# A change to a kernel

A Trainium2 kernel in raw Bass. Each change is traced through the code before it is run; then its result is given, and at the end why.

## The inputs

From the reference program:

~~~python
kernel_name = 'mk_gnn_preln_d2_gnn_r8_9b3e1d'
~~~

The reference program's inputs, by name, type and shape:

~~~text
x: float32 [6250, 64]
src: int32 [206250]
dst: int32 [206250]
edge_attr_64: float32 [206250, 64]
edge_weight: float32 [206250]
node_vec: float32 [6250]
node_vec1: float32 [6250, 1]
node_vec1_n2: float32 [6250, 1]
L0_gnn_gate_w1: float32 [4, 64, 128]
L0_gnn_gate_w2: float32 [4, 1, 64]
L0_gnn_msg_w1: float32 [4, 128, 128]
L0_gnn_msg_w2: float32 [4, 64, 128]
L1_gnn_prob_w: float32 [1, 64]
L1_gnn_review_score_w: float32 [1, 64]
L1_gnn_review_w: float32 [64, 64]
~~~

## The kernel

This version passes the check below. Parts that the changes do not touch are left out, as marked.

~~~python
import concourse.bass as bass
import numpy as np
from concourse import mybir
from contextlib import ExitStack
F32, F32R, I32 = mybir.dt.float32, mybir.dt.float32r, mybir.dt.int32
ALU = mybir.AluOpType
ACT = mybir.ActivationFunctionType
AX = mybir.AxisListType
P = 128
N = 6250
D = 64
E = 206250
H = 4
NT = -(-N // P)
NP = NT * P
ROWS = NP + P
T = 4
# ... lines 18 to 24 stand in the diff
NK = 6
NL = 3
CH = 7
NCH = NT // CH
SLOPE = 0.2
EPS = 1e-5
ZW = ROWS * W0 // P // 5
HID = NK * P
WT = HID + 4
assert NT % CH == 0 and NB >= 12 and ROWS * W0 % (P * 5) == 0
def gnn(nc, x, src, dst, src_rows, dst_rows, dst_all, edge_attr, edge_weight, node_vec, node_vec1, node_vec1_n2,
        w1, gate_w2, msg_w2, prob_w, score_w, review_w, out):
    ctx = ExitStack()
    with ctx:
        def sb(name, shape, dt=F32):
            return ctx.enter_context(nc.sbuf_tensor(name, shape, dt))
        def pb(name, shape):
            return ctx.enter_context(nc.psum_tensor(name, shape, F32))
        def sem(name):
            return ctx.enter_context(nc.semaphore(name))
# ... lines 45 to 49 left out
        src_table = dram("src_table", [NP, D + 1])
        window_table = dram("window_table", [ROWS, 2, WT])
        sums0 = [dram(f"sums0_{t}", [ROWS, W0]) for t in range(T)]
        sums1 = [dram(f"sums1_{t}", [ROWS, W1]) for t in range(T)]
        parts = [sb(f"parts{j}", [P, T, CH, W0]) for j in range(2)]
# ... lines 55 to 57 left out
        centered = sb("centered", [P, NT, D])
# ... lines 59 to 64 left out
        ident = sb("ident", [P, P])
        spare = sb("spare", [P, 1])
        before = sb("before", [P, P])
# ... lines 68 to 72 left out
        dst_all_sb = parts[1][:, :, :, :].rearrange("p a t w -> p (a t w)")[:, ZW:ZW + NB * T].bitcast(I32)
# ... lines 74 to 76 left out
        offset = sb("offset", [P, NB * T])
# ... lines 78 to 80 left out
        w1_dst = sb("w1_dst", [D, HID])
        columns = sb("columns", [P, WIN])
        h_T = [sb(f"h_T{j}", [D, P]) for j in range(2)]
        table_row = [parts[0][:, :, :, :].rearrange("p a t w -> p (a t w)")[:, 2 * j * WT:2 * (j + 1) * WT]
# ... lines 85 to 90 left out
        src_sb = [sb(f"src_sb{j}", [P, T], I32) for j in range(2)]
        gather_sb = [sb(f"gather_sb{j}", [P, T], I32) for j in range(2)]
        dst_sb = [sb(f"dst_sb{j}", [P, T], I32) for j in range(2)]
        key_rows = [sb(f"key_rows{j}", [P, T, P], I32) for j in range(2)]
        equal = [sb(f"equal{j}", [P, T, P]) for j in range(2)]
        earlier = sb("earlier", [P, T, P])
        earlier_max = sb("earlier_max", [P, T])
        target = [sb(f"target{j}", [P, T], I32) for j in range(2)]
        ends = [sb(f"ends{j}", [P, T, W1 + 1]) for j in range(2)]
        ends_T = [sb(f"ends_T{j}", [P, B]) for j in range(2)]
# ... lines 101 to 103 left out
        scaled = [sb(f"scaled{j}", [P, B]) for j in range(NL)]
        hidden = [sb(f"hidden{k}", [P, B]) for k in range(NK)]
# ... lines 106 to 112 left out
        feat = [sb(f"feat{j}", [P, T, D]) for j in range(2)]
        attn = [sb(f"attn{j}", [P, T]) for j in range(2)]
        ends1 = [sb(f"ends1_{j}", [P, T, D + 1]) for j in range(2)]
        products = hidden[4][:, :].rearrange("p (a t d) -> p a t d", a=2, d=D)
        dots = sb("dots", [P, 2, T])
        gates = sb("gates", [P, 2, T])
# ... lines 119 to 126 stand in the diff
        feat_T = beta[0:D, :, :, :].rearrange("p t h d -> p (t h d)")[:, 0:CH * P].rearrange("d (t p) -> d t p", p=P)
        ps_T = pb("ps_T", [P, B])
        ps_hidden = [pb(f"ps_hidden{j}", [P, B]) for j in range(NL)]
        ps_beta = [pb(f"ps_beta{j}", [P, B]) for j in range(2)]
        ps_alpha = pb("ps_alpha", [P, B])
        ps_sum = pb("ps_sum", [P, B])
# ... lines 133 to 137 left out
        step = sem("step")
# ... lines 139 to 142 left out
        gather_in = [sem(f"gather_in{j}") for j in range(2)]
        gathered = [sem(f"gathered{j}") for j in range(2)]
# ... lines 145 to 157 left out
        dup_step = sem("dup_step")
# ... lines 159 to 163 left out
        part_free = sem("part_free")
        edge_in1 = [sem(f"edge_in1_{j}") for j in range(2)]
        gathered1 = [sem(f"gathered1_{j}") for j in range(2)]
        dot_step = sem("dot_step")
        gates_ready = sem("gates_ready")
        terms1_step = sem("terms1_step")
        dup_step1 = sem("dup_step1")
        summed1_done = sem("summed1_done")
        summed1_ready = sem("summed1_ready")
# ... lines 173 to 178 stand in the diff
        chunk_out = sem("chunk_out")
        stored = sem("stored")
        fits_step = sem("fits_step")
        firsts_ready = sem("firsts_ready")
# ... lines 183 to 189 left out
        h_turned = sem("h_turned")
        h_T_ready = sem("h_T_ready")
        projected = sem("projected")
        high_ready = sem("high_ready")
        low_ready = sem("low_ready")
        tail_ready = sem("tail_ready")
        row_out = [sem(f"row_out{j}") for j in range(2)]
        pads_out = sem("pads_out")
        window_in = [sem(f"window_in{j}") for j in range(2)]
        ends_high_ready = sem("ends_high_ready")
        ends_low_ready = sem("ends_low_ready")
# ... lines 201 to 207 stand in the diff
            if not (isinstance(value, int) and value <= 0):
                eng.wait_ge(s, value)
        def blocks(eng, body, tail=2):
            body(0, 0, 0)
# ... lines 212 to 217 left out
        def fours(eng, body):
            for m in range(4):
                body(m, 0, m)
            with eng.Fori(1, NB // 4 - 1) as i:
                for m in range(4):
                    body(4 * i + m, i, m)
            for m in range(4):
# ... lines 225 to 230 stand in the diff
            return isinstance(b, int) and b >= NB - 2
        def settle(eng):
# ... lines 233 to 238 stand in the diff
            eng.wait_ge(fits_ready, 1)
            return eng.value_load(fits_sb[0:1, 0:1], min_val=0, max_val=1)
        def window_start(eng, b):
            return eng.value_load(first_node[0:1, bass.ds(b, 1)], min_val=0, max_val=N)
        block = ctx.enter_context(nc.Block())
        @block.sync
        def _(sp):
            sp.dma_start(x_sb[:, :, :], nodes(x)).then_inc(loaded, 16)
# ... lines 247 to 251 left out
            sp.dma_start(dots_w[:, 0, :], prob_w.broadcast_to([P, D])).then_inc(loaded, 16)
            sp.dma_start(dots_w[:, 1, :], score_w.broadcast_to([P, D])).then_inc(loaded, 16)
            sp.dma_start(review_w_sb[:, :], review_w).then_inc(loaded, 16)
            sp.dma_start(w1_dst[:, :], w1[D:P, :]).then_inc(loaded, 16)
            sp.dma_start(dst_all_sb, dst_all).then_inc(loaded, 16)
# ... lines 257 to 262 left out
            def load0(b, half, j):
                if not (isinstance(b, int) and b < 2):
                    sp.wait_ge(dup_step, 4 * (b - 1))
                    settle(sp)
                    sp.wait_ge(gathered[j], 128 * half)
                    settle(sp)
                sp.dma_start(src_sb[j][:, :], src[bass.ds(b, 1)]).then_inc(edge_in[j], 16)
                sp.dma_start(dst_sb[j][:, :], dst[bass.ds(b, 1)]).then_inc(edge_in[j], 16)
# ... lines 271 to 280 stand in the diff
                    sp.wait_ge(hot_T_ready, b - 1)
                    settle(sp)
                sp.dma_start(src_sb[j][:, :], src[bass.ds(b, 1)]).then_inc(edge_in[j], 16)
                sp.dma_start(key_rows[j][:, :, :],
                             src_rows[bass.ds(b, 1)].broadcast_to([P, T, P])).then_inc(edge_in[j], 16)
                sp.dma_start(dst_rows_sb[j][D:P, :, :],
                             dst_rows[bass.ds(b, 1)].broadcast_to([P - D, T, P])).then_inc(edge_in[j], 16)
                if not early(b):
                    sp.wait_ge(hidden_done, NK * (b - 1))
                    settle(sp)
                first = window_start(sp, b)
                for a in range(2):
                    at = D + a * WIN0
                    sp.dma_start(window[j][at:at + WIN0, :].bitcast(F32),
# ... lines 295 to 300 stand in the diff
                    j = t % 2
                    sp.wait_ge(high_ready, 2 * t + 2)
                    sp.wait_ge(low_ready, 2 * t + 2)
                    sp.wait_ge(tail_ready, t + 1)
                    sp.dma_start(window_table[0:NP].rearrange("(p t) a w -> p t a w", p=P)[:, t, :, :],
                                 table_row[j].bitcast(F32)).then_inc(row_out[j], 16)
                sp.wait_ge(pads_out, 16)
                sp.wait_ge(row_out[0], 16 * ((NT + 1) // 2))
                sp.wait_ge(row_out[1], 16 * (NT // 2))
                blocks(sp, load0_windows)
            with sp.Else():
                blocks(sp, load0)
            for c in range(NCH):
# ... lines 314 to 321 left out
            def load1(b, half, j):
                if isinstance(b, int) and b < 2:
                    sp.wait_ge(dup_step, 4 * NB)
                    sp.wait_ge(gathered[j], 128 * (NB // 2))
                else:
                    sp.wait_ge(dup_step1, 4 * (b - 1))
                    settle(sp)
                    sp.wait_ge(gathered1[j], 64 * half)
                    settle(sp)
                    sp.wait_ge(terms1_step, 4 * (b - 1))
                    settle(sp)
                sp.dma_start(src_sb[j][:, :], src[bass.ds(b, 1)]).then_inc(edge_in1[j], 16)
                sp.dma_start(dst_sb[j][:, :], dst[bass.ds(b, 1)]).then_inc(edge_in1[j], 16)
                sp.dma_start(key_rows[j][:, :, :],
                             dst_rows[bass.ds(b, 1)].broadcast_to([P, T, P])).then_inc(edge_in1[j], 16)
# ... lines 337 to 367 stand in the diff
        @block.gpsimd
        def _(pool):
            nc.gpsimd.memset(ident[:, :], 0.0).then_inc(made, 1)
            nc.gpsimd.iota(spare[:, :], pattern=[[0, 1]], base=NP, channel_multiplier=1,
                           allow_small_or_imprecise_dtypes=True).then_inc(made, 1)
            pool.wait_ge(made, 2)
            nc.gpsimd.affine_select(out=ident[:, :], in_=ident[:, :], compare_op=ALU.not_equal, fill=1.0,
                                    base=0, pattern=[[-1, P]], channel_multiplier=1).then_inc(made, 1)
            nc.gpsimd.tensor_copy(before[:, :], spare[:, 0:1].broadcast_to([P, P])).then_inc(made, 1)
# ... lines 377 to 379 left out
            nc.gpsimd.iota(node_sb[:, :], pattern=[[1, NT]], base=0, channel_multiplier=NT,
                           allow_small_or_imprecise_dtypes=True).then_inc(made, 1)
            nc.gpsimd.iota(columns[:, :], pattern=[[1, WIN]], base=0, channel_multiplier=0,
                           allow_small_or_imprecise_dtypes=True).then_inc(made, 1)
            def gather0(b, half, j):
# ... lines 385 to 389 left out
                for t in range(T):
                    pool.indirect_dma_start(
                        out=ends[j][:, t, 0:D], out_offset=None, in_=row_table,
                        in_offset=bass.IndirectOffsetOnAxis(ap=src_sb[j][:, t:t + 1], axis=0)).then_inc(gathered[j], 16)
                    pool.indirect_dma_start(
                        out=ends[j][:, t, D:2 * D + 1], out_offset=None, in_=col_table,
                        in_offset=bass.IndirectOffsetOnAxis(ap=dst_sb[j][:, t:t + 1], axis=0)).then_inc(gathered[j], 16)
# ... lines 397 to 411 left out
            def gather_tile(b, half, j, t):
# ... lines 413 to 417 left out
                pool.indirect_dma_start(
                    out=ends[j][:, t, 0:2 * D], out_offset=None, in_=twice_table,
                    in_offset=bass.IndirectOffsetOnAxis(ap=gather_sb[j][:, t:t + 1], axis=0)).then_inc(gathered[j], 16)
# ... lines 421 to 425 left out
            fit = fits(pool)
# ... lines 427 to 448 left out
            def gather1(b, half, j):
# ... lines 450 to 452 left out
                settle(pool)
                for t in range(T):
                    pool.indirect_dma_start(
                        out=ends1[j][:, t, :], out_offset=None, in_=src_table,
                        in_offset=bass.IndirectOffsetOnAxis(ap=src_sb[j][:, t:t + 1], axis=0)).then_inc(gathered1[j], 16)
            def scatter1(b, half, j):
                pool.wait_ge(dup_step1, 4 * b + 4)
                pool.wait_ge(summed1_ready, b + 1)
                for t in range(T):
                    wait(pool, scattered1[t], 16 * b)
                    settle(pool)
                    pool.indirect_dma_start(
                        out=sums1[t], out_offset=bass.IndirectOffsetOnAxis(ap=target[j][:, t:t + 1], axis=0),
                        in_=summed1[j][:, t, :], in_offset=None, compute_op=ALU.add).then_inc(scattered1[t], 16)
            def edges1(b, half, j):
# ... lines 468 to 502 stand in the diff
                gather1(1, 0, 1)
                blocks(pool, edges1)
# ... lines 505 to 514 stand in the diff
            for t in range(T):
                flat = sums0[t].rearrange("(p a) w -> p (a w)", p=P)
                for k in range(5):
                    act.dma_start(flat[:, k * ZW:(k + 1) * ZW], zeros).then_inc(zeroed, 16)
                act.dma_start(sums1[t].rearrange("(p a) w -> p a w", p=P),
                              zeros[:, 0:W1].unsqueeze(1).broadcast_to([P, ROWS // P, W1])).then_inc(zeroed, 16)
            act.wait_ge(sqrt_in, 1)
            nc.scalar.activation(stat[:, 2, :], stat[:, 1, :], ACT.Sqrt).then_inc(sqrt_out, 1)
            act.wait_ge(step, STEPS_TABLE0)
            act.dma_start(nodes(row_table), table_sb[:, :, 0:D]).then_inc(tables, 16)
            act.dma_start(nodes(col_table), table_sb[:, :, :]).then_inc(tables, 16)
            for a in range(2):
                act.dma_start(nodes(twice_table)[:, :, a * D:(a + 1) * D], table_sb[:, :, 0:D]).then_inc(tables, 16)
# ... lines 528 to 605 left out
            fit = fits(act)
            with act.If(fit):
                act.wait_ge(loaded, 16 * LOADS)
# ... lines 609 to 626 stand in the diff
                blocks(act, edges0_windows)
                scale_beta(NB - 1, 0)
                scale_beta(NB - 1, 1)
                for t in range(T):
                    copy_sum(NB - 1, t)
            with act.Else():
# ... lines 633 to 639 left out
            act.wait_ge(step, STEPS_TABLE1)
            act.dma_start(nodes(src_table), table_sb[:, :, :]).then_inc(tables, 16)
            def copy_sum1(b, j):
                act.wait_ge(summed1_done, b + 1)
                if not (isinstance(b, int) and b < 2):
                    for t in range(T):
                        act.wait_ge(scattered1[t], 16 * (b - 1))
                nc.scalar.activation(summed1[j][:, :, :].rearrange("p t w -> p (t w)"), ps_beta[j][:, :],
                                     ACT.Copy).then_inc(summed1_ready, 1)
            def edges1(b, half, j):
                act.wait_ge(dot_step, 4 * b + 4)
                wait(act, terms1_step, 4 * b)
                nc.scalar.activation(gates[:, :, :].rearrange("p a t -> p (a t)"),
                                     dots[:, :, :].rearrange("p a t -> p (a t)"), ACT.Sigmoid).then_inc(gates_ready, 1)
                if not (isinstance(b, int) and b == 0):
                    copy_sum1(b - 1, 1 - j)
            def edges1_windows(b, quad, m):
                act.wait_ge(dot_step, 4 * b + 4)
# ... lines 658 to 672 stand in the diff
            for c in range(NCH):
                act.wait_ge(feat_T_done, c + 1)
                wait(act, review_done, c)
                nc.scalar.activation(feat_T[:, 0:4, :].rearrange("d t p -> d (t p)"), ps_hidden[0][0:D, :],
                                     ACT.Copy).then_inc(feat_T_ready, 1)
                nc.scalar.activation(feat_T[:, 4:CH, :].rearrange("d t p -> d (t p)"), ps_hidden[1][0:D, 0:(CH - 4) * P],
                                     ACT.Copy).then_inc(feat_T_ready, 1)
        @block.vector
        def _(dve):
            def link(ins):
                LAYER0_STEPS[0] += 1
                ins.then_inc(step, 1)
                dve.wait_ge(step, LAYER0_STEPS[0])
# ... lines 686 to 796 left out
            def edges0_windows(b, half, j):
# ... lines 798 to 818 left out
                nc.vector.tensor_tensor(terms0[j][:, :, H * D:H * D + H], alpha_exp[:, :, :],
                                        ps_alpha[:, T * H:T * H + 2 * T].rearrange("p (t a) -> p t a", a=2)[:, :, 0:1]
                                        .broadcast_to([P, T, H]), ALU.mult).then_inc(weight_ready, 1)
                rectify_chunk(b, 5)
                dve.wait_ge(dup_step, 4 * b + 1)
                nc.vector.tensor_tensor(earlier[:, :, :], equal[j][:, :, :],
                                        before[:, :].unsqueeze(1).broadcast_to([P, T, P]), ALU.mult).then_inc(dup_step, 1)
                dve.wait_ge(dup_step, 4 * b + 2)
                nc.vector.tensor_reduce(out=earlier_max[:, :], in_=earlier[:, :, :], axis=AX.X,
                                        op=ALU.max).then_inc(dup_step, 1)
                dve.wait_ge(dup_step, 4 * b + 3)
                if not early(b):
                    for t in range(T):
                        dve.wait_ge(scattered[t], 16 * (b - 1))
                nc.vector.tensor_tensor(target[j][:, :], earlier_max[:, :], src_sb[j][:, :], ALU.max).then_inc(dup_step, 1)
                if not is_last(b):
# ... lines 835 to 841 stand in the diff
            dve.wait_ge(firsts_spread, 1)
# ... lines 843 to 851 stand in the diff
                nc.vector.tensor_reduce(out=reach[:, 2 + k:3 + k], in_=o, axis=AX.X, op=ALU.min).then_inc(fits_step, 1)
            dve.wait_ge(fits_step, 8)
            nc.vector.tensor_scalar(reach[:, 4:5], reach[:, 0:1], float(WIN - WIN0), None, ALU.add).then_inc(fits_step, 1)
            nc.vector.tensor_scalar(reach[:, 5:7], reach[:, 2:4], -1.0, float(WIN - 1), ALU.mult, ALU.add).then_inc(fits_step, 1)
            nc.vector.tensor_copy(reach[:, 7:8], reach[:, 1:2]).then_inc(fits_step, 1)
            dve.wait_ge(fits_step, 11)
            nc.vector.tensor_reduce(out=reach[:, 0:1], in_=reach[:, 4:8], axis=AX.X, op=ALU.max).then_inc(reach_ready, 1)
            dve.wait_ge(reach_turned, 1)
            nc.vector.tensor_reduce(out=first_dst[0:1, 0:1], in_=ps_sum[0:1, 0:P], axis=AX.X,
                                    op=ALU.max).then_inc(fits_step, 1)
            dve.wait_ge(fits_step, 12)
            nc.vector.tensor_scalar(fits_sb[:, :], first_dst[0:1, 0:1], float(WIN - 1), None,
                                    ALU.is_le).then_inc(fits_ready, 1)
            fit = fits(dve)
            with dve.If(fit):
# ... lines 867 to 869 left out
                nc.vector.tensor_copy(tails[:, :, :, 0], node_sb[:, :].unsqueeze(2).broadcast_to([P, NT, 2])).then_inc(tail_step, 1)
                nc.vector.tensor_copy(tails[:, :, 0, 2], pos_high[:, :].bitcast(F32)).then_inc(tail_step, 1)
                nc.vector.tensor_tensor(tails[:, :, 1, 2], pos_sb[:, :], pos_high[:, :].bitcast(F32),
                                        ALU.subtract).then_inc(tail_step, 1)
                dve.wait_ge(w_high_ready, 3)
                nc.vector.tensor_tensor(w1_split[D:P, :], w1_src[D:P, :], w1_split[D:P, :].bitcast(F32),
                                        ALU.subtract).then_inc(w_low_ready, 1)
                for t in range(NT):
# ... lines 878 to 884 stand in the diff
                rectify_chunk(0, 0)
                rectify_chunk(0, 1)
                blocks(dve, edges0_windows)
# ... lines 888 to 890 left out
            with dve.Else():
# ... lines 892 to 896 left out
            for c in range(NCH):
                q = parts[c % 2]
# ... lines 899 to 907 left out
                for t in range(CH):
                    last = nc.vector.tensor_tensor(q[:, 1, t, 0:H * D].rearrange("p (h d) -> p h d", h=H),
# ... lines 910 to 912 left out
                for t in range(CH):
                    last = nc.vector.tensor_reduce(out=mean[:, t, :], in_=q[:, 1, t, 0:H * D].rearrange("p (h d) -> p d h", h=H),
                                                   axis=AX.X, op=ALU.add)
# ... lines 916 to 924 left out
            def edges1(b, half, j):
# ... lines 926 to 944 left out
                for a in range(2):
                    dve.wait_ge(dot_step, 4 * b + 1 + a)
                    nc.vector.tensor_reduce(out=dots[:, a, :], in_=products[:, a, :, :], axis=AX.X,
                                            op=ALU.add).then_inc(dot_step, 1)
                find_targets(b, j, dst_sb, dup_step1, before_equal, before_target)
                dve.wait_ge(gates_ready, b + 1)
                nc.vector.tensor_tensor(feat_gate[:, :], gates[:, 1, :], attn[j][:, :], ALU.mult).then_inc(terms1_step, 1)
                dve.wait_ge(gathered1[j], 64 * (half + 1))
                if not (isinstance(b, int) and b < 2):
                    dve.wait_ge(summed1_done, b - 1)
                nc.vector.tensor_tensor(terms1[j][:, :, 0:D], ends1[j][:, :, 0:D],
                                        gates[:, 0, :].unsqueeze(2).broadcast_to([P, T, D]), ALU.mult).then_inc(terms1_step, 1)
                dve.wait_ge(terms1_step, 4 * b + 2)
                nc.vector.tensor_tensor(feat_gate[:, :].unsqueeze(2), feat_gate[:, :].unsqueeze(2),
                                        ends1[j][:, :, D:D + 1], ALU.mult).then_inc(terms1_step, 1)
# ... lines 960 to 971 stand in the diff
                for a in range(2):
# ... lines 973 to 1013 stand in the diff
                pe.wait_ge(gathered[j], 128 * (half + 1))
                wait(pe, ends_ready, b)
                for t in range(T):
                    last = nc.tensor.transpose(ps_T[:, t * P:(t + 1) * P], ends[j][:, t, 0:2 * D], ident[:, :])
                last.then_inc(transposed, 1)
            def first_product(b, k, j):
                if k == 0:
                    pe.wait_ge(ends_ready, b + 1)
                wait(pe, hidden_ready, NK * b + k + 1 - NL)
                nc.tensor.matmul(ps_hidden[k % NL][:, :], w1_sb[:, k * P:(k + 1) * P], ends_T[j][:, :],
                                 start=True, stop=True).then_inc(hidden_done, 1)
            def turn_src(b, half, j):
                pe.wait_ge(gathered[j], 64 * (half + 1))
                wait(pe, ends_low_ready, b)
                settle(pe)
                for t in range(T):
                    last = nc.tensor.transpose(ps_T[:, t * P:(t + 1) * P],
# ... lines 1031 to 1047 left out
            def second_product(b, k):
# ... lines 1049 to 1053 left out
                for t in range(T):
# ... lines 1055 to 1059 left out
                    last = nc.tensor.matmul(o, hidden[k][:, t * P:(t + 1) * P], w, start=True, stop=True)
# ... lines 1061 to 1119 left out
            pe.wait_ge(loaded, 16 * LOADS)
            pe.wait_ge(fits_step, 1)
            pe.wait_ge(firsts_ready, 1)
            nc.tensor.matmul(ps_sum[:, 0:NB], ones[:, :], first_dst[:, :], start=True,
# ... lines 1124 to 1140 stand in the diff
                first_product_windows(0, 1, 0, 0)
                blocks(pe, edges0_windows)
                for t in range(T):
                    sum_tile(NB - 1, t, 1)
            with pe.Else():
# ... lines 1146 to 1149 left out
            def edges1(b, half, j):
                pe.wait_ge(terms1_step, 4 * b + 4)
                pe.wait_ge(dup_step1, 4 * b + 1)
                if isinstance(b, int) and b < 2:
                    pe.wait_ge(beta_ready, 2 * NB)
                else:
                    pe.wait_ge(summed1_ready, b - 1)
                for t in range(T):
                    last = nc.tensor.matmul(ps_beta[j][:, t * W1:(t + 1) * W1], equal[j][:, t, :], terms1[j][:, t, :],
# ... lines 1159 to 1197 stand in the diff
    from concourse.bass_utils import run_bass_kernel_spmd
    def padded(a, n, value=0):
        a = np.asarray(a)
        return np.concatenate([a, np.full((n - a.shape[0],) + a.shape[1:], value, a.dtype)])
    src, dst = padded(src, EP, N), padded(dst, EP, N)
    first = np.concatenate([np.asarray(L0_gnn_gate_w1).reshape(2 * P, P), np.asarray(L0_gnn_msg_w1).reshape(4 * P, P)])
    arrays = {
        "x": padded(x, NP),
        "src": src.reshape(NB, P, T), "dst": dst.reshape(NB, P, T),
        "src_rows": src.reshape(NB, P, T).transpose(0, 2, 1), "dst_rows": dst.reshape(NB, P, T).transpose(0, 2, 1),
        "dst_all": dst.reshape(NB, P, T).transpose(1, 0, 2).reshape(P, NB * T),
        "edge_attr": padded(edge_attr_64, EP).reshape(NB, P, T, D),
        "edge_weight": padded(edge_weight, EP).reshape(NB, P, T),
        "node_vec": padded(node_vec, NP, 1).reshape(P, NT),
        "node_vec1": padded(node_vec1, NP).reshape(P, NT),
# ... lines 1213 to 1226 left out
~~~

## The check

Each version is built for the chip and then run in the instruction-level simulator with its race detector on. The run must end, and the outputs must be finite and agree with the reference within bounds. A version can fail by a data race, a semaphore race, a deadlock, NaN or inf, wrong values, a read of memory that it has not written, or a refusal by the build. The simulator fills memory that was never written with NaN and refuses most reads of bytes that still belong to an earlier tile.

## Change 1, to the kernel above

~~~diff
--- before.py
+++ after.py
@@ -18,7 +18,7 @@
 B = T * P
 NB = 4 * -(-E // (4 * B))
 WIN0 = 32
-WIN = 64
+WIN = 128
 EP = NB * B
 W0 = H * D + H + 1
 W1 = 2 * D
@@ -119,8 +119,13 @@
         feat_gate = sb("feat_gate", [P, T])
         terms1 = [hidden[j][:, :].rearrange("p (t w) -> p t w", w=W1) for j in range(2)]
         summed1 = [hidden[2 + j][:, :].rearrange("p (t w) -> p t w", w=W1) for j in range(2)]
-        hot = [sb(f"hot{j}", [P, T, WIN]) for j in range(2)]
-        window_sum = [sb(f"window_sum{w}", [WIN, W1]) for w in range(2)]
+        ends1_windows = ends1 + [ends[j][:, :, 0:D + 1] for j in range(2)]
+        feat_windows = feat + [ends_T[j][:, 0:T * D].rearrange("p (t d) -> p t d", d=D) for j in range(2)]
+        terms1_windows = [hidden[m][:, :].rearrange("p (t w) -> p t w", w=W1) for m in range(4)]
+        attn_windows = attn + [sb(f"attn{j}", [P, T]) for j in range(2, 4)]
+        src_windows = src_sb + gather_sb
+        hot = equal
+        window_sum = sb("window_sum", [WIN, W1])
         inverse = sb("inverse", [P, CH, H])
         empty = sb("empty", [P, CH])
         mean = beta_scaled[:, 0:CH * D].rearrange("p (t d) -> p t d", d=D)
@@ -173,6 +178,8 @@
         scattered1 = [sem(f"scattered1_{t}") for t in range(T)]
         part_in1 = [sem(f"part_in1_{j}") for j in range(2)]
         part_sum1 = sem("part_sum1")
+        copies_added = sem("copies_added")
+        mean_step = sem("mean_step")
         feat_T_done = sem("feat_T_done")
         feat_T_ready = sem("feat_T_ready")
         review_done = sem("review_done")
@@ -201,7 +208,9 @@
         hot_T_ready = sem("hot_T_ready")
         hot_ready = sem("hot_ready")
         window_copied = sem("window_copied")
-        window_added = [sem(f"window_added{w}") for w in range(2)]
+        edge_in1w = [sem(f"edge_in1w{m}") for m in range(4)]
+        gathered1w = [sem(f"gathered1w{m}") for m in range(4)]
+        window_added = sem("window_added")
         sums1_landed = sem("sums1_landed")
         settled = sem("settled")
         def wait(eng, s, value):
@@ -225,6 +234,8 @@
                 body(NB - 4 + m, NB // 4 - 1, m)
         def early(b):
             return isinstance(b, int) and b < 2
+        def first_four(b):
+            return isinstance(b, int) and b < 4
         def is_last(b):
             return isinstance(b, int) and b == NB - 1
         def is_last_two(b):
@@ -233,6 +244,8 @@
             eng.sem_inc(settled, 1)
         def nodes(dram_ap):
             return dram_ap.rearrange("(p t) w -> p t w", p=P)
+        def project_bank(t, k):
+            return (ps_hidden if t % 2 == 0 else ps_beta)[k]
         LAYER0_STEPS = [0]
         LOADS = 13 + H
         def fits(eng):
@@ -271,10 +284,10 @@
                 sp.dma_start(key_rows[j][:, :, :],
                              src_rows[bass.ds(b, 1)].broadcast_to([P, T, P])).then_inc(edge_in[j], 16)
             def load0_windows(b, half, j):
-                if not early(b):
-                    sp.wait_ge(gathered[j], 64 * half)
+                if not is_last_two(b):
+                    sp.wait_ge(gathered[j], 64 * (half + 1))
                     settle(sp)
-                sp.dma_start(gather_sb[j][:, :], src[bass.ds(b, 1)]).then_inc(gather_in[j], 16)
+                    sp.dma_start(gather_sb[j][:, :], src[bass.ds(b + 2, 1)]).then_inc(gather_in[j], 16)
                 if not early(b):
                     sp.wait_ge(dup_step, 4 * (b - 1))
                     settle(sp)
@@ -295,6 +308,8 @@
                                  window_table[bass.ds(first, WIN0), a, :]).then_inc(window_in[j], 16)
             fit = fits(sp)
             with sp.If(fit):
+                for b in range(2):
+                    sp.dma_start(gather_sb[b][:, :], src[b:b + 1]).then_inc(gather_in[b], 16)
                 sp.wait_ge(zeros_set, 1)
                 sp.dma_start(window_table[NP:NP + P].rearrange("n a w -> n (a w)"), zeros[:, 0:2 * WT]).then_inc(pads_out, 16)
                 for t in range(NT):
@@ -337,31 +352,37 @@
                 sp.dma_start(feat[j][:, :, :], edge_attr[bass.ds(b, 1)]).then_inc(edge_in1[j], 16)
                 sp.dma_start(attn[j][:, :], edge_weight[bass.ds(b, 1)]).then_inc(edge_in1[j], 16)
             def load1_windows(b, quad, m):
-                j, half = m % 2, 2 * quad + m // 2
-                if early(b):
-                    sp.wait_ge(gathered[j], 64 * (NB // 2))
+                if first_four(b):
+                    sp.wait_ge(gathered[0], 64 * (NB // 2))
+                    sp.wait_ge(gathered[1], 64 * (NB // 2))
+                    sp.wait_ge(dup_step, 4 * NB)
                 else:
-                    sp.wait_ge(gathered1[j], 64 * half)
+                    sp.wait_ge(gathered1w[m], 64 * quad)
                     settle(sp)
-                    sp.wait_ge(terms1_step, 4 * (b - 1))
+                    sp.wait_ge(terms1_step, 4 * (b - 3))
                     settle(sp)
-                sp.dma_start(src_sb[j][:, :], src[bass.ds(b, 1)]).then_inc(edge_in1[j], 16)
-                sp.dma_start(feat[j][:, :, :], edge_attr[bass.ds(b, 1)]).then_inc(edge_in1[j], 16)
-                sp.dma_start(attn[j][:, :], edge_weight[bass.ds(b, 1)]).then_inc(edge_in1[j], 16)
+                sp.dma_start(src_windows[m][:, :], src[bass.ds(b, 1)]).then_inc(edge_in1w[m], 16)
+                sp.dma_start(feat_windows[m][:, :, :], edge_attr[bass.ds(b, 1)]).then_inc(edge_in1w[m], 16)
+                sp.dma_start(attn_windows[m][:, :], edge_weight[bass.ds(b, 1)]).then_inc(edge_in1w[m], 16)
             with sp.If(fit):
                 fours(sp, load1_windows)
             with sp.Else():
                 blocks(sp, load1)
-            for c in range(NCH):
-                if c == 0:
-                    sp.wait_ge(sums1_landed, 1)
-                if c < 2:
-                    sp.wait_ge(part_free, NCH)
-                else:
-                    sp.wait_ge(part_free, NCH + c - 1)
-                for t in range(T):
-                    sp.dma_start(parts[c % 2][:, t, :, 0:W1],
-                                 nodes(sums1[t][0:NP, :])[:, c * CH:(c + 1) * CH, :]).then_inc(part_in1[c % 2], 16)
+            def read_sums1(copies):
+                for c in range(NCH):
+                    if c == 0:
+                        sp.wait_ge(sums1_landed, 1)
+                    if c < 2:
+                        sp.wait_ge(part_free, NCH)
+                    else:
+                        sp.wait_ge(part_free, NCH + c - 1)
+                    for t in range(copies):
+                        sp.dma_start(parts[c % 2][:, t, :, 0:W1],
+                                     nodes(sums1[t][0:NP, :])[:, c * CH:(c + 1) * CH, :]).then_inc(part_in1[c % 2], 16)
+            with sp.If(fit):
+                read_sums1(1)
+            with sp.Else():
+                read_sums1(T)
             sp.wait_ge(chunk_out, NCH)
             sp.dma_start(nodes(out), x_sb[:, :, :]).then_inc(stored, 16)
             sp.wait_ge(stored, 16)
@@ -468,35 +489,33 @@
                 if not is_last_two(b):
                     gather1(b + 2, half + 1, j)
                 scatter1(b, half, j)
-            def gather1_windows(b, half, j):
-                pool.wait_ge(edge_in1[j], 48 * (half + 1))
-                if not early(b):
-                    pool.wait_ge(terms1_step, 4 * (b - 1))
+            def gather1_windows(b, quad, m):
+                pool.wait_ge(edge_in1w[m], 48 * (quad + 1))
+                if not first_four(b):
+                    pool.wait_ge(terms1_step, 4 * (b - 3))
                 settle(pool)
                 for t in range(T):
                     pool.indirect_dma_start(
-                        out=ends1[j][:, t, :], out_offset=None, in_=src_table,
-                        in_offset=bass.IndirectOffsetOnAxis(ap=src_sb[j][:, t:t + 1], axis=0)).then_inc(gathered1[j], 16)
+                        out=ends1_windows[m][:, t, :], out_offset=None, in_=src_table,
+                        in_offset=bass.IndirectOffsetOnAxis(ap=src_windows[m][:, t:t + 1], axis=0)).then_inc(gathered1w[m], 16)
+            def add_window(quad):
+                first = window_start(pool, 4 * quad)
+                pool.wait_ge(window_copied, quad + 1)
+                settle(pool)
+                if not (isinstance(quad, int) and quad == 0):
+                    pool.wait_ge(window_added, 16 * quad)
+                    settle(pool)
+                pool.dma_start(sums1[0][bass.ds(first, WIN), :], window_sum[:, :],
+                               accum_op=ALU.add).then_inc(window_added, 16)
             def edges1_windows(b, quad, m):
-                if not is_last_two(b):
-                    gather1_windows(b + 2, 2 * quad + m // 2 + 1, m % 2)
-                if m % 2:
-                    w = m // 2
-                    first = window_start(pool, b - 1)
-                    pool.wait_ge(window_copied, 2 * quad + w + 1)
-                    settle(pool)
-                    if not (isinstance(quad, int) and quad == 0):
-                        pool.wait_ge(window_added[w], 16 * quad)
-                        settle(pool)
-                    pool.dma_start(sums1[w][bass.ds(first, WIN), :], window_sum[w][:, :],
-                                   accum_op=ALU.add).then_inc(window_added[w], 16)
+                gather1_windows(b, quad, m)
+                if m == 2 and not first_four(b):
+                    add_window(quad - 1)
             pool.wait_ge(tables, 80)
             with pool.If(fit):
-                gather1_windows(0, 0, 0)
-                gather1_windows(1, 0, 1)
                 fours(pool, edges1_windows)
-                for w in range(2):
-                    pool.wait_ge(window_added[w], 16 * (NB // 4))
+                add_window(NB // 4 - 1)
+                pool.wait_ge(window_added, 16 * (NB // 4))
                 pool.sem_inc(sums1_landed, 1)
             with pool.Else():
                 gather1(0, 0, 0)
@@ -505,10 +524,10 @@
                 for t in range(T):
                     pool.wait_ge(scattered1[t], 16 * NB)
                 pool.sem_inc(sums1_landed, 1)
-            for c in range(NCH):
-                pool.wait_ge(part_in1[c % 2], 64 * (c // 2 + 1))
-                nc.gpsimd.tensor_tensor(parts[c % 2][:, 2, :, 0:W1], parts[c % 2][:, 2, :, 0:W1],
-                                        parts[c % 2][:, 3, :, 0:W1], ALU.add).then_inc(part_sum1, 1)
+                for c in range(NCH):
+                    pool.wait_ge(part_in1[c % 2], 64 * (c // 2 + 1))
+                    nc.gpsimd.tensor_tensor(parts[c % 2][:, 2, :, 0:W1], parts[c % 2][:, 2, :, 0:W1],
+                                            parts[c % 2][:, 3, :, 0:W1], ALU.add).then_inc(part_sum1, 1)
         @block.scalar
         def _(act):
             act.wait_ge(zeros_set, 1)
@@ -609,18 +628,23 @@
                 nc.scalar.activation(w1_split[:, :], w1_src[:, :], ACT.Copy).then_inc(w_high_ready, 1)
                 for j in range(2):
                     nc.scalar.activation(window[j][0:D, 0:HID], w1_src[0:D, :], ACT.Copy).then_inc(w_high_ready, 1)
-                for t in range(NT):
-                    j = t % 2
+                def copy_column(t):
                     act.wait_ge(h_turned, t + 1)
                     if t >= 2:
                         act.wait_ge(projected, 2 * (t - 1))
-                    nc.scalar.activation(h_T[j][:, :], ps_T[0:D, 0:P], ACT.Copy).then_inc(h_T_ready, 1)
+                    nc.scalar.activation(h_T[t % 2][:, :], ps_T[0:D, (t % 2) * P:(t % 2 + 1) * P], ACT.Copy).then_inc(h_T_ready, 1)
+                copy_column(0)
+                copy_column(1)
+                for t in range(NT):
+                    j = t % 2
                     for k, n in enumerate((B, HID - B)):
                         act.wait_ge(projected, 2 * t + k + 1)
                         if t >= 2:
                             act.wait_ge(row_out[j], 16 * (t // 2))
-                        nc.scalar.activation(table_row[j][:, 0, k * B:k * B + n], ps_hidden[k][:, 0:n],
+                        nc.scalar.activation(table_row[j][:, 0, k * B:k * B + n], project_bank(t, k)[:, 0:n],
                                              ACT.Copy).then_inc(high_ready, 1)
+                    if t + 2 < NT:
+                        copy_column(t + 2)
                 round_ends(0, 0)
                 scale_chunk(0, 0)
                 scale_chunk(0, 1)
@@ -658,15 +682,15 @@
                 wait(act, terms1_step, 4 * b)
                 nc.scalar.activation(gates[:, :, :].rearrange("p a t -> p (a t)"),
                                      dots[:, :, :].rearrange("p a t -> p (a t)"), ACT.Sigmoid).then_inc(gates_ready, 1)
-                if m % 2:
-                    copy_window(b - 1, quad, m // 2)
-            def copy_window(b, quad, w):
-                act.wait_ge(summed1_done, b + 2)
-                if not (isinstance(quad, int) and quad == 0):
-                    act.wait_ge(window_added[w], 16 * quad)
-                nc.scalar.activation(window_sum[w][:, :], ps_beta[w][0:WIN, 0:W1], ACT.Copy).then_inc(window_copied, 1)
+                if m == 0 and not first_four(b):
+                    copy_window(quad - 1)
+            def copy_window(quad):
+                act.wait_ge(summed1_done, 4 * quad + 4)
+                wait(act, window_added, 16 * quad)
+                nc.scalar.activation(window_sum[:, :], ps_beta[0][0:WIN, 0:W1], ACT.Copy).then_inc(window_copied, 1)
             with act.If(fit):
                 fours(act, edges1_windows)
+                copy_window(NB // 4 - 1)
             with act.Else():
                 blocks(act, edges1)
                 copy_sum1(NB - 1, 1)
@@ -835,7 +859,7 @@
                     rectify_chunk(b + 1, 0)
                     rectify_chunk(b + 1, 1)
             dst_blocks = dst_all_sb.rearrange("p (w e) -> p w e", e=T)
-            dst_pairs = dst_all_sb.rearrange("p (w e) -> p w e", e=2 * T)
+            dst_fours = dst_all_sb.rearrange("p (w e) -> p w e", e=4 * T)
             nc.vector.memset(ones[:, :], 1.0).then_inc(fits_step, 1)
             nc.vector.tensor_copy(first_dst[:, :], dst_blocks[0:1, :, 0]).then_inc(firsts_ready, 1)
             nc.vector.tensor_copy(first_node[:, :], dst_blocks[0:1, :, 0]).then_inc(fits_step, 1)
@@ -843,9 +867,9 @@
             nc.vector.tensor_tensor(offset0.rearrange("p (w e) -> p w e", e=T), dst_blocks,
                                     ps_sum[:, 0:NB].unsqueeze(2).broadcast_to([P, NB, T]),
                                     ALU.subtract).then_inc(fits_step, 1)
-            nc.vector.tensor_tensor(offset[:, :].rearrange("p (w e) -> p w e", e=2 * T), dst_pairs,
-                                    ps_sum[:, 0:NB].rearrange("p (w a) -> p w a", a=2)[:, :, 0:1]
-                                    .broadcast_to([P, NB // 2, 2 * T]), ALU.subtract).then_inc(fits_step, 1)
+            nc.vector.tensor_tensor(offset[:, :].rearrange("p (w e) -> p w e", e=4 * T), dst_fours,
+                                    ps_sum[:, 0:NB].rearrange("p (w a) -> p w a", a=4)[:, :, 0:1]
+                                    .broadcast_to([P, NB // 4, 4 * T]), ALU.subtract).then_inc(fits_step, 1)
             dve.wait_ge(fits_step, 4)
             for k, o in enumerate((offset0, offset[:, :])):
                 nc.vector.tensor_reduce(out=reach[:, k:k + 1], in_=o, axis=AX.X, op=ALU.max).then_inc(fits_step, 1)
@@ -878,7 +902,7 @@
                     j = t % 2
                     for k, n in enumerate((B, HID - B)):
                         dve.wait_ge(high_ready, 2 * t + k + 1)
-                        nc.vector.tensor_tensor(table_row[j][:, 1, k * B:k * B + n], ps_hidden[k][:, 0:n],
+                        nc.vector.tensor_tensor(table_row[j][:, 1, k * B:k * B + n], project_bank(t, k)[:, 0:n],
                                                 table_row[j][:, 0, k * B:k * B + n].bitcast(F32),
                                                 ALU.subtract).then_inc(low_ready, 1)
                 split_ends(0, 0, 0)
@@ -960,12 +984,11 @@
                 dve.wait_ge(terms1_step, 4 * b + 3)
                 nc.vector.tensor_tensor(terms1[j][:, :, D:W1], feat[j][:, :, :],
                                         feat_gate[:, :].unsqueeze(2).broadcast_to([P, T, D]), ALU.mult).then_inc(terms1_step, 1)
-            def edges1_windows(b, quad, m):
-                j, half = m % 2, 2 * quad + m // 2
-                dve.wait_ge(edge_in1[j], 48 * (half + 1))
+            def edge_gates(b, quad, m):
+                dve.wait_ge(edge_in1w[m], 48 * (quad + 1))
                 wait(dve, dot_step, 4 * b)
                 for a in range(2):
-                    nc.vector.tensor_tensor(products[:, a, :, :], feat[j][:, :, :],
+                    nc.vector.tensor_tensor(products[:, a, :, :], feat_windows[m][:, :, :],
                                             dots_w[:, a, :].unsqueeze(1).broadcast_to([P, T, D]),
                                             ALU.mult).then_inc(dot_step, 1)
                 wait(dve, gates_ready, b)
@@ -973,41 +996,59 @@
                     dve.wait_ge(dot_step, 4 * b + 1 + a)
                     nc.vector.tensor_reduce(out=dots[:, a, :], in_=products[:, a, :, :], axis=AX.X,
                                             op=ALU.add).then_inc(dot_step, 1)
+            def edges1_windows(b, quad, m):
+                edge_gates(b, quad, m)
                 if not early(b):
                     dve.wait_ge(summed1_done, b - 1)
-                nc.vector.tensor_tensor(hot[j][:, :, :], columns[:, :].unsqueeze(1).broadcast_to([P, T, WIN]),
+                nc.vector.tensor_tensor(hot[m % 2][:, :, :], columns[:, :].unsqueeze(1).broadcast_to([P, T, WIN]),
                                         offset[:, bass.ds(b * T, T)].unsqueeze(2).broadcast_to([P, T, WIN]),
                                         ALU.is_equal).then_inc(hot_ready, 1)
                 dve.wait_ge(gates_ready, b + 1)
-                nc.vector.tensor_tensor(feat_gate[:, :], gates[:, 1, :], attn[j][:, :], ALU.mult).then_inc(terms1_step, 1)
-                dve.wait_ge(gathered1[j], 64 * (half + 1))
-                nc.vector.tensor_tensor(terms1[j][:, :, 0:D], ends1[j][:, :, 0:D],
+                nc.vector.tensor_tensor(feat_gate[:, :], gates[:, 1, :], attn_windows[m][:, :], ALU.mult).then_inc(terms1_step, 1)
+                dve.wait_ge(gathered1w[m], 64 * (quad + 1))
+                nc.vector.tensor_tensor(terms1_windows[m][:, :, 0:D], ends1_windows[m][:, :, 0:D],
                                         gates[:, 0, :].unsqueeze(2).broadcast_to([P, T, D]), ALU.mult).then_inc(terms1_step, 1)
                 dve.wait_ge(terms1_step, 4 * b + 2)
                 nc.vector.tensor_tensor(feat_gate[:, :].unsqueeze(2), feat_gate[:, :].unsqueeze(2),
-                                        ends1[j][:, :, D:D + 1], ALU.mult).then_inc(terms1_step, 1)
+                                        ends1_windows[m][:, :, D:D + 1], ALU.mult).then_inc(terms1_step, 1)
                 dve.wait_ge(terms1_step, 4 * b + 3)
-                nc.vector.tensor_tensor(terms1[j][:, :, D:W1], feat[j][:, :, :],
+                nc.vector.tensor_tensor(terms1_windows[m][:, :, D:W1], feat_windows[m][:, :, :],
                                         feat_gate[:, :].unsqueeze(2).broadcast_to([P, T, D]), ALU.mult).then_inc(terms1_step, 1)
             with dve.If(fit):
                 fours(dve, edges1_windows)
             with dve.Else():
                 blocks(dve, edges1)
-            for c in range(NCH):
+            def add_copies(c):
                 q = parts[c % 2]
                 dve.wait_ge(part_in1[c % 2], 64 * (c // 2 + 1))
-                link(nc.vector.tensor_tensor(q[:, 0, :, 0:W1], q[:, 0, :, 0:W1], q[:, 1, :, 0:W1], ALU.add))
+                nc.vector.tensor_tensor(q[:, 0, :, 0:W1], q[:, 0, :, 0:W1], q[:, 1, :, 0:W1], ALU.add).then_inc(copies_added, 1)
                 dve.wait_ge(part_sum1, c + 1)
-                link(nc.vector.tensor_tensor(q[:, 0, :, 0:W1], q[:, 0, :, 0:W1], q[:, 2, :, 0:W1], ALU.add))
+                dve.wait_ge(copies_added, 2 * c + 1)
+                nc.vector.tensor_tensor(q[:, 0, :, 0:W1], q[:, 0, :, 0:W1], q[:, 2, :, 0:W1], ALU.add).then_inc(copies_added, 1)
+                dve.wait_ge(copies_added, 2 * c + 2)
+            def finish_chunk(c, add):
+                q = parts[c % 2]
+                if add:
+                    add_copies(c)
+                else:
+                    dve.wait_ge(part_in1[c % 2], 16 * (c // 2 + 1))
                 dve.wait_ge(review_done, c + 1)
-                link(nc.vector.tensor_tensor(mean[:, :, :], q[:, 0, :, 0:D],
-                                             ps_sum[:, 0:CH * D].rearrange("p (t d) -> p t d", t=CH), ALU.add))
+                nc.vector.tensor_tensor(mean[:, :, :], q[:, 0, :, 0:D],
+                                        ps_sum[:, 0:CH * D].rearrange("p (t d) -> p t d", t=CH), ALU.add).then_inc(mean_step, 1)
+                dve.wait_ge(mean_step, c + 1)
                 nc.vector.tensor_tensor(mean[:, :, :], mean[:, :, :],
                                         ci_sb[:, c * CH:(c + 1) * CH].unsqueeze(2).broadcast_to([P, CH, D]),
                                         ALU.mult).then_inc(part_free, 1)
                 dve.wait_ge(part_free, NCH + c + 1)
                 nc.vector.tensor_tensor(x_sb[:, c * CH:(c + 1) * CH, :], x_sb[:, c * CH:(c + 1) * CH, :],
                                         mean[:, :, :], ALU.add).then_inc(chunk_out, 1)
+                dve.wait_ge(chunk_out, c + 1)
+            with dve.If(fit):
+                for c in range(NCH):
+                    finish_chunk(c, False)
+            with dve.Else():
+                for c in range(NCH):
+                    finish_chunk(c, True)
         @block.tensor
         def _(pe):
             def transpose_ends(b, half, j):
@@ -1124,17 +1165,22 @@
                              stop=True).then_inc(firsts_spread, 1)
             pe.wait_ge(reach_ready, 1)
             nc.tensor.transpose(ps_sum[0:1, 0:P], reach[:, 0:1], ident[:, :]).then_inc(reach_turned, 1)
+            def turn_column(t):
+                wait(pe, h_T_ready, t - 1)
+                nc.tensor.transpose(ps_T[0:D, (t % 2) * P:(t % 2 + 1) * P], centered[:, t, :], ident[:, :]).then_inc(h_turned, 1)
             fit = fits(pe)
             with pe.If(fit):
                 pe.wait_ge(step, STEPS_TABLE0 - 2)
                 pe.wait_ge(w_low_ready, 1)
                 for t in range(NT):
-                    wait(pe, h_T_ready, t)
-                    nc.tensor.transpose(ps_T[0:D, 0:P], centered[:, t, :], ident[:, :]).then_inc(h_turned, 1)
+                    if t == 0:
+                        turn_column(0)
+                    if t < NT - 1:
+                        turn_column(t + 1)
                     pe.wait_ge(h_T_ready, t + 1)
                     for k, n in enumerate((B, HID - B)):
-                        wait(pe, low_ready, 2 * (t - 1) + k + 1)
-                        nc.tensor.matmul(ps_hidden[k][:, 0:n], h_T[t % 2][:, :], w1_dst[:, k * B:k * B + n],
+                        wait(pe, low_ready, 2 * (t - 2) + k + 1)
+                        nc.tensor.matmul(project_bank(t, k)[:, 0:n], h_T[t % 2][:, :], w1_dst[:, k * B:k * B + n],
                                          start=True, stop=True).then_inc(projected, 1)
                 turn_src(0, 0, 0)
                 first_product_windows(0, 0, 0, 0)
@@ -1159,39 +1205,46 @@
                                             start=True, stop=True)
                 last.then_inc(summed1_done, 1)
             def edges1_windows(b, quad, m):
-                j, w = m % 2, m // 2
                 pe.wait_ge(terms1_step, 4 * b + 4)
                 pe.wait_ge(hot_ready, b + 1)
-                if j == 0:
-                    if isinstance(b, int) and b < 4:
+                if m == 0:
+                    if first_four(b):
                         pe.wait_ge(beta_ready, 2 * NB)
                     else:
-                        pe.wait_ge(window_copied, 2 * quad + w - 1)
-                for t in range(T):
-                    last = nc.tensor.matmul(ps_beta[w][0:WIN, 0:W1], hot[j][:, t, :], terms1[j][:, t, :],
-                                            start=(j == 0 and t == 0), stop=(j == 1 and t == T - 1))
+                        pe.wait_ge(window_copied, quad)
+                for t in range(T):
+                    last = nc.tensor.matmul(ps_beta[0][0:WIN, 0:W1], hot[m % 2][:, t, :], terms1_windows[m][:, t, :],
+                                            start=(m == 0 and t == 0), stop=(m == 3 and t == T - 1))
                 last.then_inc(summed1_done, 1)
             with pe.If(fit):
                 fours(pe, edges1_windows)
             with pe.Else():
                 blocks(pe, edges1)
-            for c in range(NCH):
-                pe.wait_ge(step, STEPS_SUMS1 + 3 * c)
+            def project_sums(c, added):
+                if added:
+                    pe.wait_ge(copies_added, 2 * c + 2)
+                else:
+                    pe.wait_ge(part_in1[c % 2], 16 * (c // 2 + 1))
                 wait(pe, feat_T_ready, 2 * c)
                 for t in range(CH):
                     last = nc.tensor.transpose(ps_hidden[t // 4][0:D, (t % 4) * P:(t % 4 + 1) * P],
                                                parts[c % 2][:, 0, t, D:W1], ident[:, :])
                 last.then_inc(feat_T_done, 1)
                 pe.wait_ge(feat_T_ready, 2 * c + 2)
-                wait(pe, step, STEPS_SUMS1 + 3 * c - 2 if c else 0)
+                wait(pe, mean_step, c)
                 for t in range(CH):
                     last = nc.tensor.matmul(ps_sum[:, t * D:(t + 1) * D], feat_T[:, t, :], review_w_sb[:, :],
                                             start=True, stop=True)
                 last.then_inc(review_done, 1)
+            with pe.If(fit):
+                for c in range(NCH):
+                    project_sums(c, False)
+            with pe.Else():
+                for c in range(NCH):
+                    project_sums(c, True)
 NORM_STEPS = 8
 STEPS_TABLE0 = 2 + NORM_STEPS + 2
 STEPS_TABLE1 = STEPS_TABLE0 + 8 * NCH + NORM_STEPS + 2
-STEPS_SUMS1 = STEPS_TABLE1 + 2
 def kernel(x, src, dst, edge_attr_64, edge_weight, node_vec, node_vec1, node_vec1_n2, L0_gnn_gate_w1,
            L0_gnn_gate_w2, L0_gnn_msg_w1, L0_gnn_msg_w2, L1_gnn_prob_w, L1_gnn_review_score_w, L1_gnn_review_w):
     import concourse.bacc as bacc
~~~

### Trace

1. Hunks in order.
- Constants: `WIN` 64 to 128.
- Buffers: four-deep views over `ends`, `ends_T`, `hidden` and `gather_sb`; `hot = equal`; one `window_sum`; two new `attn` tiles.
- Semaphores: `copies_added`, `mean_step`, `edge_in1w`, `gathered1w`, and a single `window_added`.
- Helpers: `first_four`, `project_bank`.
- sync: gather indices prefetched by two blocks; `load1_windows` four deep; `read_sums1(copies)`.
- gpsimd: `gather1_windows`, `add_window`; the chunk add moves into Else.
- scalar: `copy_column` with halves of `ps_T`; one `copy_window` per quad.
- vector: `dst_fours`, `project_bank`, four-deep terms, `finish_chunk`.
- tensor: `turn_column` one ahead, alternating banks, one group of four blocks in `ps_beta[0]`, `project_sums`.

2. Shapes. T = 4, B = 512, NB = 4·101 = 404, NT = 49, NP = 6272, ROWS = 6400. `hot` needs [128, 4, 128], which is `equal`'s shape. `terms1_windows` needs 4·128 = 512 columns, the width of `hidden`. `feat_windows[2]` takes 256 of 512 columns of `ends_T`. `window_sum` has 128 partitions, legal. A window start of at most 6250 ends at 6378, inside 6400. `dst_fours` gives 101 groups of 16, and 404 columns of `ps_sum` split by four. Two 1 KiB/… `hot` tiles (2 KiB each pair member 1 KiB) go away, so space shrinks.

3. Does the fits test keep its meaning? `reach[:, 4:5]` adds WIN − WIN0 = 96, so layer 0 still requires offset at most 31; the quad offset must be at most 127. The minima are turned by `-1.0` and `WIN - 1`, which demands at least 0. Consistent.

4. Does the gather prefetch on sync deadlock? The first indices are loaded before the blocks. At b, `sp.wait_ge(gathered[j], 64 * (half + 1))` needs block b's own gathers, whose indices came from the prologue or from block b − 2. The increments per `gather_in[j]` total 1 + 201 = 202 = NB/2. Block b's transpose (`turn_src`) already needs the same gathers before its products. The order of the gathers inside the pool's loop is in the lines left out, so only the printed dependence is settled; it has no cycle.

5. Are the borrowed buffers free when layer 1 begins? sync passes the layer 0 `parts` loop first, and pool passes `pool.wait_ge(tables, 80)`, which needs `src_table`, written after `STEPS_TABLE1`. That step consumes the layer 0 sums, so the earlier reads of `ends`, `ends_T` and `equal` lie behind it as far as the printed chain shows. For a middle block b = 10, m = 2, quad = 2: sync waits `gathered1w[2]` ≥ 128 and `terms1_step` ≥ 28, that is, block 6 finished. The `feat`, `attn` and `src` reads of block 6 are covered.

6. The window sums. Quad 0: PE blocks 0..3 accumulate in `ps_beta[0]`, with start only at m = 0, t = 0. ACT's `copy_window(0)`, run at block 4, waits `summed1_done` ≥ 4. PE's block 4 waits `window_copied` ≥ 1. Pool adds quad 0 at block 6 after `window_copied` ≥ 1, and ACT's `copy_window(1)` waits `window_added` ≥ 16. The last quad 100 is copied after `fours`, and pool waits 16·101. `hot[m % 2]` and the terms are rewritten after `summed1_done` ≥ b − 1, which covers block b − 2. No cycle and no gap.

7. The last chunks. In the fitting branch one DMA per chunk raises `part_in1[c % 2]` by 16, and both readers wait 16·(c//2 + 1). For c = 3 sync waits `part_free` ≥ NCH + 2, which is chunk 1 finished, its transposes included through `review_done`. `mean_step` ≥ c keeps PE off `ps_sum` until chunk c − 1 was read; `chunk_out` protects `mean`. Closed.

8. The projection banks. `project_bank` alternates `ps_hidden` and `ps_beta`. PE at t waits `low_ready` ≥ 2(t − 2) + k + 1, so the DVE read of trip t − 2 in that bank is over. The vector read follows ACT's through `high_ready`. `h_T[t % 2]` is rewritten after `projected` ≥ 2(t − 1). These are ordered.

9. The turned columns. `ps_T` is [128, 512] fp32, 2 KiB per partition, one bank. PE writes `ps_T[0:D, (t % 2) * P:(t % 2 + 1) * P]`, and ACT reads the same form: different columns, but the same bank and partitions 0..63. Can PE write one half while ACT reads the other?

Trip 0 on PE: `turn_column(0)` has `wait(pe, h_T_ready, -1)`, which is skipped, and raises `h_turned` to 1. `turn_column(1)` has `wait(pe, h_T_ready, 0)`, also skipped, and writes columns 128..255. ACT's `copy_column(0)` needs only `h_turned` ≥ 1 and then reads columns 0..127. No semaphore orders that read with the second transpose.

A middle trip, t = 20: `turn_column(21)` waits `h_T_ready` ≥ 20, so copies 0..19 are done and copy 20 may still be running. ACT's `copy_column(20)` waits `h_turned` ≥ 21 and `projected` ≥ 38; neither mentions transpose 21. At the last, `turn_column(48)` and `copy_column(47)` are loose in the same way. The removed `wait(pe, h_T_ready, t)` used to demand that every earlier copy was finished before the next transpose.

The Trainium skill (PSUM page) says that TensorE writing and ScalarE reading one bank and 32-partition quadrant at once raises `PSUM_COLLISION`, even at disjoint columns, and asks for guarding by bank and quadrant rather than by address. Halves of one bank are therefore no double buffer. This one stays open.

10. Weighing. The bytes in step 9 are disjoint, so values alone need not betray it, but a bank conflict counts among the races. The pair is unordered from the very first trip and on all later ones, in the branch whose bounds the data is likely to meet. It comes before all of layer 1, where nothing else stayed open; the hidden pool order in step 4 is a smaller doubt. The forecast is a race on the bank of `ps_T` between PE's transpose t + 1 and ACT's copy t.

Verdict before the run: it fails with a data race (chance of passing: 14 in 100).

### Result

The version failed with a data race.

~~~text
PsumBankConflict: PSUM bank conflict (core 0): Activation READ(ps_T) and the earlier PE WRITE(ps_T) both use PSUM bank 0, partitions 0-31, and nothing orders them: the earlier instruction is PE instruction #4 and engine Activation is only synchronized with PE instructions through #3.
Prior Instruction I-5687 :  PE Matmult out=[dt.float32@ps_T_set+128:[[512, 64], [1, 128]]] in=[dt.float32@ident_set:[[128, 128], [1, 128]], dt.float32@centered_set+64:[[3136, 128], [1, 64]]] start_tensor_calc=True stop_tensor_calc=True is_transpose=True tile_size=(128, 64) tile_position=(0, 0)  update:S[h_turned]++1
Current Instruction I-2389 : ACT Activation wait:S[h_turned]>=1 out=[dt.float32@h_T0_set:[[128, 64], [1, 128]]] in=[dt.float32@ps_T_set:[[512, 64], [1, 128]], 0, 1, 0] func=ActivationFunctionType.Copy  update:S[h_T_ready]++1
~~~

## Trying a fix

Step 9 found this fault. The cited write, PE instruction #4, is `turn_column(1)` into `ps_T_set+128`; the cited Activation read is `copy_column(0)`, waiting `h_turned` ≥ 1, which PE #3 satisfies. Both halves occupy bank 0, partitions 0-31. The second column needs another bank.

~~~diff
--- before.py
+++ after.py
@@ -245,4 +245,6 @@
         def nodes(dram_ap):
             return dram_ap.rearrange("(p t) w -> p t w", p=P)
+        def turn_bank(t):
+            return ps_T if t % 2 == 0 else ps_hidden[2]
         def project_bank(t, k):
             return (ps_hidden if t % 2 == 0 else ps_beta)[k]
@@ -633,5 +635,5 @@
                     if t >= 2:
                         act.wait_ge(projected, 2 * (t - 1))
-                    nc.scalar.activation(h_T[t % 2][:, :], ps_T[0:D, (t % 2) * P:(t % 2 + 1) * P], ACT.Copy).then_inc(h_T_ready, 1)
+                    nc.scalar.activation(h_T[t % 2][:, :], turn_bank(t)[0:D, 0:P], ACT.Copy).then_inc(h_T_ready, 1)
                 copy_column(0)
                 copy_column(1)
@@ -1168,5 +1170,5 @@
             def turn_column(t):
                 wait(pe, h_T_ready, t - 1)
-                nc.tensor.transpose(ps_T[0:D, (t % 2) * P:(t % 2 + 1) * P], centered[:, t, :], ident[:, :]).then_inc(h_turned, 1)
+                nc.tensor.transpose(turn_bank(t)[0:D, 0:P], centered[:, t, :], ident[:, :]).then_inc(h_turned, 1)
             fit = fits(pe)
             with pe.If(fit):
~~~

Columns t and t + 1 now use different banks, and `h_T_ready` ≥ t − 1 covers copy t − 2, the last reader of the bank being rewritten. `project_bank` takes only entries 0 and 1 of `ps_hidden`, so entry 2 is spare here; PE's final wait for 49 copies frees it before layer 0. No space or count changes. The risk is a later fault in the four-deep layer 1 buffers or the gather prefetch, whose surroundings are partly left out. Chance of passing: 73 in 100.

The patched version passed the check.

The run confirms that consecutive columns in `ps_T` and `ps_hidden[2]` satisfy the check; the patched version was not run on a chip. The patch cures the fault: it adds no wait, keeps the transpose one ahead of the copy, and gives up only an accumulator bank that `project_bank` leaves unused. The layer 1 buffers and the gather prefetch, named as risks, passed in the same run.

## Why change 1 failed

The deciding rule is in the Trainium skill (PSUM page): engines must be kept apart by bank and quadrant, not by address. The page says a chip raises `PSUM_COLLISION` and colliding reads mostly return wrong data, so a chip run that overlaps them is harmed (not run). Before the change `wait(pe, h_T_ready, t)` finished copy t − 1 before transpose t, so one bank was enough.

The trace in hindsight. Step 9 decided it, by running trip 0 and placing both column ranges in one bank. What it calls halves are 128 columns each, quarters of the 512-column bank. The recounted numbers hold: 202 gather increments, `terms1_step` at 28 for block 10, `projected` at 38 for copy 20. Steps 4 and 5 rested partly on left-out lines, the pool's gather order and the reads that end layer 0. The failing run says nothing of these, but the patched version keeps those lines unchanged and met the check, so the simulator found no fault there.

To carry over. When a change lets a transpose run one ahead of the copy that reads it, check that the two buffers share no PSUM bank and 32-partition quadrant, since disjoint columns of one 2 KiB bank still conflict between TensorE and ScalarE in the same quadrant unless a wait orders them.
